# A change to a kernel

A Trainium2 kernel in raw Bass. Each change is traced through the code before it is run; then its result is given, and at the end why.

## The inputs

From the reference program:

~~~python
kernel_name = 'mk_adaln_d1_jaxref_r4_48d38d'
~~~

The reference program's inputs, by name, type and shape:

~~~text
L0_attn_x: float32 [4, 1024, 256]
L0_attn_w_qkv: float32 [768, 256]
L0_attn_b_qkv: float32 [768]
L0_attn_w_o: float32 [256, 256]
L0_attn_b_o: float32 [256]
L0_ffn_gate_weight: float32 [32, 256]
L0_ffn_e_score_correction_bias: float32 [32]
L0_ffn_experts_gate_up: float32 [32, 256, 256]
L0_ffn_experts_down: float32 [32, 256, 128]
L0_ffn_shared_gate_w: float32 [256, 256]
L0_ffn_shared_up_w: float32 [256, 256]
L0_ffn_shared_down_w: float32 [256, 256]
L0_c: float32 [4, 256]
L0_wmod: float32 [256, 1536]
~~~

## The kernel

This version passes the check below. Parts that the changes do not touch are left out, as marked.

~~~python
import itertools
from contextlib import ExitStack
import concourse.bass as bass
from concourse import mybir
from concourse.alu_op_type import AluOpType as ALU
ACT = mybir.ActivationFunctionType
F32 = mybir.dt.float32
BF16 = mybir.dt.bfloat16
I32 = mybir.dt.int32
AX = mybir.AxisListType
P = 128
B, S, D = 4, 1024, 256
H, HD = 16, 16
T = B * S
KC = D // P
CH = 512
TPC = CH // P
CPB = S // CH
# ... lines 19 to 22 left out
HALF = P // 2
TERMS = 3
QROWS = TERMS * HD
# ... lines 26 to 28 left out
E, TOPK = 32, 6
# ... lines 30 to 33 left out
ROUTED_SCALE = 2.5
WORD = 4
EBITS = 5
TILES = (T * TOPK - E) // P + E
CAP = T + P
LIST_ROWS = E * CAP + E * P
TARGET = D + E
ROW = D + 2 * E
RES_ROWS = T * TOPK + 2 * E * P
QH = S // 512
STEPS = QH * KT
RING = 3
AHEAD = 3
LAST = B * CPB - 1
WINDOW = 2 * STEPS
# ... lines 49 to 55 stand in the diff
FIRST_GUESS = 0x5F3759DF
ROUNDS = 3
CONSTS = 7 + WORD
VALS_LOADS = 2 * KC
QPART = S
GPART = 4 * QPART + KT * HG * 2 * HD
GU_PART = 10
# ... lines 63 to 65 left out
def wait(eng, sem, value):
    if not isinstance(value, int) or value > 0:
        eng.wait_ge(sem, value)
# ... lines 69 to 98 left out
def load_group(sp, env, b, g, first=0, end=LOADS):
    n = 0
    for r in range(TERMS):
        for q_or_k, (rows, parts) in enumerate((((env.qa, env.qb), Q_PART), ((env.ka, env.kb), K_PART))):
            for x in range(2):
                for to, part in zip(rows, parts):
# ... lines 105 to 114 left out
def projection_phase(nc, env):
    NCH = B * CPB
# ... lines 117 to 120 left out
    with ExitStack() as ctx:
        def sb(name, shape, dt):
            return ctx.enter_context(nc.sbuf_tensor(name, shape, dt))
# ... lines 124 to 131 left out
        xhat = sb("xhat", [P, 2, TPC, D], F32)
# ... lines 133 to 157 left out
        x_in, v_stored = ([env.sem(f"proj_{n}{u}") for u in range(CPB)] for n in ("x_in", "v_stored"))
# ... lines 159 to 167 left out
        def _(sp):
            def load(c, u):
                wait(sp, normed, c - 1)
# ... lines 171 to 181 left out
            def fetch_queries_keys(c):
                if c == CPB:
                    sp.wait_ge(env.key_ones, 2 * NG)
                    for j in range(QKT):
                        sp.wait_ge(qk_stored[j], 16 * CPB)
                    for u in range(CPB):
                        sp.wait_ge(v_stored[u], 16 * NG)
                load_group(sp, env, 0, 0, SHARE * (c - CPB), SHARE * (c - CPB + 1))
# ... lines 190 to 195 left out
            for c in range(NCH):
                if c + 2 < NCH:
                    load(c + 2, c % CPB)
                store(c, c // CPB, c % CPB)
                if c >= CPB:
# ... lines 201 to 203 left out
            for u in range(CPB):
                sp.wait_ge(v_stored[u], 16 * NG * B)
        @block.gpsimd
        def _(pool):
# ... lines 208 to 213 left out
            for h in range(NG):
                for x in range(2):
                    at = HALF * x + HALF // 2
                    wait(pool, env.key_ones, 2 * h + x)
# ... lines 218 to 226 left out
        def _(dve):
            LN_LINKS = 8
            def norm(c, b, u):
                chain = Chain(dve, ch, LN_LINKS * c)
                dve.wait_ge(x_in[u], 16 * (b + 1))
                for i in range(TPC):
                    ins = nc.vector.bn_stats(stats[:, u, i], xin[:, u, i])
                chain.link(ins)
# ... lines 235 to 237 left out
                wait(dve, turned, KC * (c - 1))
                for i in range(TPC):
                    ins = nc.vector.tensor_scalar(xhat[:, u, i], xin[:, u, i], mean[:, u, i:i + 1], rstd[:, u, i:i + 1],
                                                  ALU.subtract, ALU.mult)
                ins.then_inc(normed, 1)
# ... lines 243 to 269 left out
            def values(c, b, u):
                if isinstance(c, int) and c == 0:
                    dve.wait_ge(bv_in, 16)
                for n in range(2):
                    dve.wait_ge(v_done, 2 * c + n + 1)
                    if n == 0:
                        wait(dve, v_stored[u], 16 * NG * b)
# ... lines 277 to 280 left out
            def body(b, last):
                for u in range(CPB):
                    c = b * CPB + u
                    if not (last and u == CPB - 1):
# ... lines 285 to 298 left out
        def _(act):
# ... lines 300 to 302 left out
            def modulate(c, b, u):
                if isinstance(c, int) and c == 0:
                    act.wait_ge(chan_ok, 2)
                for k in range(KC):
                    act.wait_ge(turned, KC * c + k + 1)
                    if k == 0:
                        wait(act, v_done, 2 * (c - 1))
                    nc.scalar.activation(hT[:, u, k], psT[:, k], ACT.Identity, bias=env.modc[:, 0, k, bass.ds(b, 1)],
                                         scale=env.modc[:, 1, k, bass.ds(b, 1)]).then_inc(modulated, 1)
            def evacuate(c, j):
# ... lines 313 to 315 left out
                wait(act, qk_stored[j], 16 * c)
# ... lines 317 to 322 left out
            def body(b, last):
                for u in range(CPB):
                    c = b * CPB + u
                    if not (last and u == CPB - 1):
# ... lines 327 to 332 left out
                    if not (last and u == CPB - 1):
# ... lines 334 to 342 left out
        def _(pe):
            def turn(c, u):
                pe.wait_ge(normed, c + 1)
                wait(pe, modulated, KC * c)
                for k in range(KC):
                    for i in range(TPC):
                        mm = nc.tensor.transpose(psT[:, k, i * P:(i + 1) * P], xhat[:, u, i, k * P:(k + 1) * P],
                                                 env.ident[:])
                    mm.then_inc(turned, 1)
            def queries_keys(c, u):
                pe.wait_ge(modulated, KC * (c + 1))
                for j in range(QKT):
                    wait(pe, p0_ok, QKT * (c - 1) + j + 1)
# ... lines 356 to 379 left out
            def values(c, u):
                if isinstance(c, int) and c == 0:
                    pe.wait_ge(rows_ok, 1)
                for n in range(2):
                    wait(pe, v_ok, 2 * (c - 1) + n + 1)
# ... lines 385 to 389 left out
            def body(b, last):
                for u in range(CPB):
                    c = b * CPB + u
                    queries_keys(c, u)
                    if not (last and u == CPB - 1):
# ... lines 395 to 401 left out
class Ring:
    def __init__(self, pieces, total):
# ... lines 404 to 412 left out
        for step in range(STEPS * B * NG):
# ... lines 414 to 417 left out
            c, w = divmod(step, WINDOW)
            if c and w in HOSTED:
                take((c - 1, w))
def project_half(pe, env, c, half, to):
    if half == 0:
        pe.wait_ge(env.vals_ok, c + 1)
        pe.wait_ge(env.wo_ok, c // CPB + 1)
# ... lines 425 to 431 left out
def turn_half(pe, env, c, k, to):
    if k == 0:
        pe.wait_ge(env.h2_ok, c + 1)
    for i in range(TPC):
        mm = env.nc.tensor.transpose(to[:, i * P:(i + 1) * P], env.rows_of(c)[:, i, k * P:(k + 1) * P], env.ident[:])
# ... lines 437 to 455 left out
def turned_out(act, env, c, k, of):
    act.wait_ge(env.turned, KC * c + k + 1)
    if k == 0:
        wait(act, env.h2T_out, 16 * min(c, LAST - 1))
    env.nc.scalar.activation(env.h2T_of(c)[:, k], of, ACT.Copy).then_inc(env.h2T_ok, 1)
def half_scores(act, env, c, of):
    act.wait_ge(env.gated, c + 1)
    wait(act, env.sc_ok, c)
    env.nc.scalar.activation(env.bent[:], of[:, 0:TPC * E], ACT.Tanh, scale=0.5).then_inc(env.bent_ok, 1)
def route_part(dve, env, chain, c, d, of):
    v = env.nc.vector
    b = c // CPB
# ... lines 468 to 474 left out
    def largest(of, width, top=env.top):
        for i in range(TPC):
            ins = v.max(top[:, i], of[:, i, 0:width])
        return ins
    def strike(of, keys, left):
        for i in range(TPC):
            ins = v.match_replace(left[:, i], keys[:, i], of[:, i], STRUCK)
        return ins
    if c < LAST and (d == VALUES or 56 <= d < 70 or d in (100, 117)):
# ... lines 484 to 487 left out
    elif d in (48, 52):
# ... lines 489 to 491 left out
        pair = slice(half * TPC // 2, (half + 1) * TPC // 2)
        v.tensor_tensor(env.x2[:, TPC * c + 2 * half:TPC * c + 2 * half + 2], of.rearrange("p (i d) -> p i d", i=2),
                        env.xin[:, pair], ALU.add).then_inc(env.x2_ok, 1)
# ... lines 495 to 519 left out
    elif d == 59:
        ready()
        v.tensor_scalar(env.minus_half[:], env.var[:], -0.5, None, ALU.mult)
        then(v.tensor_scalar(env.guess[:], env.var[:].bitcast(I32), 1, None, ALU.arith_shift_right))
    elif d == 60:
        ready()
        then(v.tensor_scalar(env.rstd[:].bitcast(I32), env.guess[:], -1.0, float(FIRST_GUESS), ALU.mult, ALU.add))
# ... lines 527 to 543 left out
    elif d == 101 and c == LAST:
        dve.wait_ge(env.slot_read, LAST)
# ... lines 546 to 549 left out
    elif d == 102:
        if c == LAST:
# ... lines 552 to 556 left out
    elif d == 104:
        ready()
        then(v.tensor_copy(env.gkeys[:, :, 0:TOPG], env.top[:, :, 0:TOPG]))
# ... lines 560 to 573 left out
    elif d == 109:
        ready()
        then(v.tensor_copy(env.keys[:, :, 0:TOPK], env.top[:, :, 0:TOPK]))
# ... lines 577 to 582 left out
    elif d == 112:
        dve.wait_ge(env.sel_ok, c + 1)
        v.tensor_tensor_scan(env.rank[:].rearrange("p i e -> p (i e)"), env.ones[:, 0:TPC * E],
                             env.sel[:].rearrange("p i e -> p (i e)"), 0.0, ALU.mult, ALU.add)
        then(v.tensor_tensor(env.chosen[:], env.sc[:], env.sel[:], ALU.mult))
    elif d == 113:
        ready()
        then(v.tensor_reduce(env.wsum[:], env.chosen[:], AX.X, ALU.add))
    elif d == 114:
        ready()
        then(v.tensor_scalar(env.wsum[:], env.wsum[:], 1e-20, None, ALU.add))
    elif d == 115:
        ready()
        if c < LAST:
            v.reciprocal(env.wrec[:], env.wsum[:]).then_inc(env.wrec_ok, 1)
        else:
# ... lines 599 to 606 stand in the diff
    elif d == 116:
        dve.wait_ge(env.placed, c + 1)
        wait(dve, env.placed_read, c)
        then(v.tensor_tensor(env.slot[:], of[:, 0:TPC * E].rearrange("p (i e) -> p i e", i=TPC),
                             bc(env.following[:, c % 2].unsqueeze(1), TPC, E), ALU.add))
        v.tensor_tensor(env.following[:, (c + 1) % 2], of[:, TPC * E:(TPC + 1) * E], env.following[:, c % 2], ALU.add
                        ).then_inc(env.placed_read, 1)
    elif d == 118:
        ready()
        then(v.tensor_tensor(env.slot[:], env.slot[:], env.sel[:], ALU.mult))
    elif d == 119:
        ready()
        if c < LAST:
            wait(dve, env.slot_read, c)
            largest(env.slot, E, env.places).then_inc(env.slot_ok, 1)
        else:
# ... lines 623 to 629 stand in the diff
    HALF_PIECES = PIECES // QH
    COLS = HG * KT // QH
    PAIRS = HG // 2
    NGR = B * NG
    ALL = STEPS * NGR
    with ExitStack() as ctx:
        def sb(name, shape, dt):
            return ctx.enter_context(nc.sbuf_tensor(name, shape, dt))
# ... lines 638 to 642 left out
        spare_to = env.h2Ts[:, 0].rearrange("p k t -> p (k t)").bitcast(I32).rearrange("p (e f) -> p e f", e=E)
# ... lines 644 to 649 left out
        (scored, exp_ok, summed, piece_done, piece_read, max_ready, max_stored, max_there, o_read,
         o_stored, den_in, divided, inv_stored, ch) = (
            env.sem("att_" + n) for n in ("scored", "exp_ok", "summed", "piece_done", "piece_read",
                                          "max_ready", "max_stored", "max_there", "o_read", "o_stored", "den_in", "divided", "inv_stored", "chain"))
        env.inv_stored = inv_stored
        env.exp_ok, env.summed, env.piece_read, env.o_read, env.o_stored = exp_ok, summed, piece_read, o_read, o_stored
        loaded = env.loaded
        pads_built, spare_in, const_in = (env.sem("att_" + n) for n in ("pads_built", "spare_in", "const_in"))
        env.max_stored = max_stored
        env.const_in = const_in
        env.spare_in = spare_in
# ... lines 661 to 667 left out
        def chunk_at(step):
            c, w = divmod(step, WINDOW)
# ... lines 670 to 676 left out
        def _(sp):
# ... lines 678 to 713 left out
            def load_x(c):
                wait(sp, env.x2_ok, 2 * c)
                sp.dma_start(env.xin[:], x_d[c]).then_inc(env.x_in, 16)
            def load_values(c, to, of):
                b, u = divmod(c, CPB)
                for m in range(KC):
                    sp.dma_start(
                        to[:, m].rearrange("p (h a) -> p h a", h=H // CPB),
                        of[b, u * H // CPB:(u + 1) * H // CPB].rearrange("h (m r) d a -> m (r d) h a", m=KC)[m]
# ... lines 723 to 736 left out
            def finish_values(group):
# ... lines 738 to 740 left out
                if group % 2:
                    wait(sp, env.projected, 2 * c)
                    wait(sp, env.h2_ok, c)
                    load_values(c, env.vals, env.o_d)
                if group + 1 < NGR:
                    store_max(2 * group + 3)
                store_inverse(group)
                if group + 1 < NGR:
                    load_max(2 * group + 3)
# ... lines 750 to 761 stand in the diff
                    finish_values(group - 1)
                    b, g = divmod(group - 1, NG)
                    sp.wait_ge(summed, STEPS * group)
                    if b < B - 1:
                        load_group(sp, env, b + 1, g)
                    else:
                        load_gate_up(sp, env, GU_PART * g, GU_PART * (g + 1))
                if group % 2 and 0 <= c < LAST - 1:
# ... lines 770 to 777 stand in the diff
            for n in range(2):
                sp.wait_ge(env.h2T_out, 16 * (n + 1))
                sp.dma_start(env.h2Ts[:, n], env.h2T_d[n]).then_inc(env.h2T_in[n], 16)
            finish_values(NGR - 1)
        @block.gpsimd
        def _(pool):
# ... lines 784 to 786 left out
            g.memset(env.pad_row[:, 0:TARGET], 0.0).then_inc(pads_built, 1)
            g.iota(env.pad_row[:, TARGET:ROW].bitcast(I32), [[P, E]], base=T * TOPK, channel_multiplier=1
                   ).then_inc(pads_built, 1)
            g.iota(spare_to[:], [[P, E], [0, E]], base=T * TOPK + E * P, channel_multiplier=1).then_inc(pads_built, 1)
            g.memset(env.ones[:], 1.0).then_inc(env.consts, 1)
            g.iota(env.following[:, 0], [[CAP, E]], base=1, channel_multiplier=0, **floats).then_inc(env.consts, 1)
            g.iota(env.list_at[:], [[CAP, E]], base=1, channel_multiplier=0, **floats).then_inc(env.consts, 1)
            g.iota(env.pad_at[:], [[0, 1]], base=-1, channel_multiplier=1, **floats).then_inc(env.consts, 1)
            g.iota(env.tok6[:], [[TOPK * P - TOPK, TPC]], base=-1, channel_multiplier=TOPK, **floats).then_inc(env.consts, 1)
# ... lines 796 to 809 left out
            def inverse_deviations(c):
# ... lines 811 to 820 left out
                g.tensor_scalar(env.rstd[:].bitcast(I32), env.var[:].bitcast(I32), -0.5, float(FIRST_GUESS), ALU.mult,
# ... lines 822 to 828 left out
            def scale_out(b):
                pool.wait_ge(env.projected, 2 * CPB * b)
# ... lines 831 to 835 left out
                pool.wait_ge(env.bent_ok, c + 1)
                g.tensor_scalar(env.sc[:].rearrange("p i e -> p (i e)"), env.bent[:], 0.5, 0.5, ALU.mult, ALU.add
                                ).then_inc(env.sc_ok, 1)
                pool.wait_ge(env.sc_ok, c + 1)
                g.tensor_tensor(env.sfc[:], env.sc[:], env.ebias[:].unsqueeze(1).to_broadcast([P, TPC, E]), ALU.add
                                ).then_inc(env.sfc_ok, 1)
# ... lines 842 to 884 stand in the diff
            steps = Chain(dve, env.dve_chain)
            env.steps = steps
            v = nc.vector
            def piece_maximum(group, n):
                dve.wait_ge(piece_done, PIECES * group + n + 1)
                x, h, qh, qt, kh = piece_at(n)
                v.tensor_reduce(piece_max[:, qh, (x * PAIRS + h) * KT // QH + qt, kh:kh + 1], bank_of("piece", PIECES * group + n),
                                AX.X, ALU.max, negate=True).then_inc(piece_read, 1)
            def finish(k):
# ... lines 894 to 897 left out
                wait(dve, max_stored, 4 * 16 * k)
                v.transpose(neg_max_t[:], neg_max[:]).then_inc(max_ready, 1)
            def divide(group):
                dve.wait_ge(den_in, 16 * (group + 1))
                wait(dve, inv_stored, 16 * group)
# ... lines 903 to 931 left out
        def _(act):
            def copy_out(group, qh):
                act.wait_ge(summed, STEPS * group + KT * (qh + 1))
                if qh == 0:
                    wait(act, o_stored, 16 * 2 * HG * group)
                nc.scalar.activation(o_sb[:, :, qh * 32:(qh + 1) * 32], psO[:].rearrange("p (a r) -> p r a", r=HD),
                                     ACT.Copy).then_inc(o_read, 1)
            def beside(step, pair):
                c, w = chunk_at(step)
                if c >= 0 and pair == 1 and w in (TURN, TURN + 1):
                    turned_out(act, env, c, w - TURN, bank_of(c, w))
                if c >= 0 and pair == 1 and w == GATE:
                    half_scores(act, env, c, bank_of(c, w))
            for step in range(ALL):
                for pair in range(2):
                    act.wait_ge(scored, 2 * step + pair + 1)
                    if pair == 0:
                        wait(act, summed, step - 1)
                    nc.scalar.activation(probs[:, step % 2, 2 * pair:2 * pair + 2], psE[:, pair], ACT.Exp,
                                         scale=HD ** -0.5).then_inc(exp_ok, 1)
                    beside(step, pair)
# ... lines 953 to 959 left out
        def _(pe):
# ... lines 961 to 975 left out
            def piece(group, n):
# ... lines 977 to 980 left out
                rows = slice(HALF * x, HALF * x + QROWS)
                qt += qh * KT // QH
                nc.tensor.matmul(bank_of(*user), qa[g][rows, h, qt * P:(qt + 1) * P],
                                 ka[g][rows, h, kh * 512:(kh + 1) * 512], start=True, stop=True
                                 ).then_inc(piece_done, 1)
            def scores(step, g, s, pair):
                wait(pe, exp_ok, 2 * (step - 1) + pair + 1)
                qh, kt = s // KT, s % KT
                for q, k, rows in ((qa, ka, QROWS + 1), (qb, kb, QROWS)):
                    for x in (0, 1) if pair == 0 else (1, 0):
                        part = slice(HALF * x, HALF * x + rows)
                        mm = nc.tensor.matmul(psE[:, pair, x], k[g][part, pair, kt * P:(kt + 1) * P],
                                              q[g][part, pair, qh * 512:(qh + 1) * 512], start=(q is qa),
                                              stop=(q is qb))
                mm.then_inc(scored, 1)
            def weighted_values(step):
# ... lines 997 to 999 left out
                if kt == 0:
                    wait(pe, o_read, QH * group + qh)
                for h in range(HG):
                    x, pair = divmod(h, PAIRS)
                    mm = nc.tensor.matmul(psO[32 * h:32 * h + 32], va[g][:, kt, 32 * h:32 * h + 32],
                                          probs[:, s % 2, 2 * pair + x], start=(kt == 0), stop=(kt == KT - 1))
                mm.then_inc(summed, 1)
# ... lines 1007 to 1040 left out
                    piece(to, first + 2)
                    piece(to, first + 3)
                route_products(step)
            weighted_values(ALL - 1)
def load_gate_up(sp, env, first, end):
    sp.dma_start(env.gu_w[:, first:end], env.guT[first:end].rearrange("e (k p) n -> p e k n", p=P)).then_inc(env.gu_in, 16)
def scatter_chunk(nc, env, c, first=0, end=TPC * TOPK):
# ... lines 1048 to 1054 stand in the diff
    BANKS = 3
    ORDER = (LAST - 1, *range(LAST - 1), LAST)
    SP_PADS = 22
    ACT_PADS = 4
    STEPS_ALL = STEPS * B * NG
    with ExitStack() as ctx:
        def sb(name, shape, dt=F32):
            return ctx.enter_context(nc.sbuf_tensor(name, shape, dt))
# ... lines 1063 to 1068 left out
        table = sb("table", [P, 2, 2], I32)
        total, need_f, need_cum = (sb(n, [P, E]) for n in ("total", "need_f", "need_cum"))
        need_i = sb("need_i", [P, E], I32)
# ... lines 1072 to 1080 left out
        env.y_read, env.table_ok = y_read, table_ok
        def turned_of(n):
            c = ORDER[n]
            return env.h2T_of(c) if c >= LAST - 1 else h2Ts[:, (n - 1) % 2]
        def batch_number(n):
            return sum(ORDER[i] // CPB != ORDER[i - 1] // CPB for i in range(1, n + 1))
# ... lines 1087 to 1090 left out
        def pad(eng, e):
            end = eng.value_load(env.pad_slot[0:1, e:e + 1], min_val=0, max_val=LIST_ROWS - P)
            eng.dma_start(env.lists[bass.ds(end, P)], env.pad_row[:]).then_inc(env.pads_out, 16)
        @block.sync
        def _(sp):
            sp.wait_ge(env.spare_in, 16 * (E + 1))
            sp.wait_ge(env.vals_in, 16 * VALS_LOADS * (LAST + 1))
# ... lines 1098 to 1105 left out
        def _(pool):
            pool.wait_ge(env.routed, 1)
            scatter_chunk(nc, env, LAST)
        @block.scalar
        def _(act):
# ... lines 1111 to 1115 left out
            def gate_shared(n, m):
                act.wait_ge(gu_done, 2 * (SC * n + m) + 1)
                if m == 0:
                    wait(act, y_done, n - 1)
# ... lines 1120 to 1123 left out
            act.wait_ge(env.h2T_out, 16 * (LAST - 1))
            fetch(3)
            gate_shared(2, 0)
            for k in range(KC):
                turned_out(act, env, LAST, k, psT[:, k])
# ... lines 1129 to 1131 left out
            half_scores(act, env, LAST, psGP[:])
# ... lines 1133 to 1147 left out
        def _(dve):
# ... lines 1149 to 1154 left out
            def scale_shared(k):
# ... lines 1156 to 1158 left out
                v.tensor_tensor(env.wsd_g[k % 2][:], env.wsd[:], bc(env.modb[:, ORDER[n] // CPB, 3].unsqueeze(1), KC, D),
# ... lines 1160 to 1165 left out
            def add_shared(n):
                c = ORDER[n]
                dve.wait_ge(y_done, n + 1)
                x2 = env.x2[:, TPC * c:TPC * (c + 1)]
                v.tensor_tensor(x2, psX[:], x2, ALU.add).then_inc(y_read, 1)
            def part(d, of=None):
                route_part(dve, env, steps, LAST, d, of)
            def normalise():
                dve.wait_ge(env.inverted, 1)
                for i in range(TPC):
                    ins = v.tensor_scalar(env.xhat[:, i], env.x2[:, TPC * LAST + i], env.mean[:, i:i + 1],
                                          env.rstd[:, i:i + 1], ALU.subtract, ALU.mult)
                link(ins)
                link(v.tensor_tensor(env.xhat[:], env.xhat[:], bc(env.modb[:, B - 1, 2].unsqueeze(1), TPC, D), ALU.mult))
                v.tensor_tensor(env.last_rows[:, :, 0:D], env.xhat[:], bc(env.modb[:, B - 1, 1].unsqueeze(1), TPC, D),
                                ALU.add).then_inc(env.h2_ok, 1)
            scale_shared(0)
            for m in range(SC):
# ... lines 1184 to 1206 left out
            dve.wait_ge(env.placed_read, LAST + 1)
# ... lines 1208 to 1226 left out
            link(v.tensor_scalar(tile_c[:], tile_e[:, :, WORD - 1], float(CAP), None, ALU.mult))
# ... lines 1228 to 1238 left out
            add_shared(LAST)
        @block.tensor
        def _(pe):
            t_ = nc.tensor
            def shared_in(n, m, side):
                c = ORDER[n]
                if m == 0 and side == 0 and c < LAST - 1:
                    pe.wait_ge(h2T_in[(n - 1) % 2], 16 * ((n + 1) // 2))
                if m == 0 and side == 0 and c == LAST:
                    pe.wait_ge(env.h2T_ok, KC * (LAST + 1))
# ... lines 1249 to 1256 left out
            def shared_out(n):
                pe.wait_ge(wsd_ok, batch_number(n) + 1)
                pe.wait_ge(a_ok, SC * (n + 1))
                wait(pe, y_read, n)
# ... lines 1261 to 1273 left out
            pe.wait_ge(env.placed_read, LAST)
            shared_out(0)
            rest_in(1)
            for half in range(2):
                project_half(pe, env, LAST, half, psT[:, half])
# ... lines 1279 to 1282 left out
            for k in range(KC):
                turn_half(pe, env, LAST, k, psT[:, k])
# ... lines 1285 to 1287 left out
            gate(pe, env, LAST, psGP[:])
# ... lines 1289 to 1291 left out
            pe.wait_ge(env.bent_ok, LAST + 1)
            place(pe, env, LAST, psGP[:])
# ... lines 1294 to 1298 left out
            shared_out(LAST)
def expert_phase(nc, env, block):
    DEEP = 8
    STEPS = TILES + 3
    with ExitStack() as ctx:
        def sb(name, shape, dt=F32):
            return ctx.enter_context(nc.sbuf_tensor(name, shape, dt))
        gu_w = env.gu_w
        down_w = env.down_w
        place = env.wo_g[0:1].rearrange("o k d -> o (k d)").bitcast(I32).rearrange("o (t n) -> o t n", n=2)
        rows = [(env.rows if u < TPC else env.last_rows)[:, u % TPC] for u in range(DEEP)]
# ... lines 1310 to 1316 stand in the diff
        (place_in, x_done, x_ok, dest_ok, gu_done, silu_ok, act_ok, a_done, a_ok, y_done, y_ok,
         marked, released) = (env.sem("ex_" + n) for n in (
            "place_in", "x_done", "x_ok", "dest_ok", "gu_done", "silu_ok", "act_ok", "a_done", "a_ok",
            "y_done", "y_ok", "marked", "released"))
        rows_in, scattered = ([env.sem(f"ex_{n}{u}") for u in range(DEEP)] for n in ("rows_in", "scattered"))
        env.landed = scattered
        def over_steps(eng, body):
            for s in range(DEEP):
                body(s, s)
            with eng.Fori(1, TILES // DEEP) as i:
                for u in range(DEEP):
                    body(DEEP * i + u, u)
            for s in range(TILES // DEEP * DEEP, STEPS):
                body(s, s % DEEP)
        def exists(t):
            return not isinstance(t, int) or 0 <= t < TILES
        def experts(eng, carried=False):
            words = {}
            over = eng.alloc_register("word_over") if carried else None
            def expert(t, u, back):
                k, n = divmod(u - back + WORD - 1, WORD)
                if isinstance(t, int):
                    key = (t - u) // DEEP, k
# ... lines 1340 to 1343 left out
                elif carried and k == DEEP // WORD and key[0] in ("round", 0):
                    eng.reg_load(over, place[0:1, bass.ds(t - u + WORD * k, 1), 1])
# ... lines 1346 to 1348 left out
                else:
                    words[key] = eng.value_load(place[0:1, bass.ds(t - u + WORD * k, 1), 1], min_val=0,
# ... lines 1351 to 1354 left out
        def _(sp):
# ... lines 1356 to 1359 left out
            def body(t, u):
                if exists(t):
                    row = sp.value_load(place[0:1, bass.ds(t, 1), 0], min_val=0, max_val=LIST_ROWS - P)
                    wait(sp, x_done, t - DEEP + 1)
                    wait(sp, dest_ok, t - DEEP + 1)
                    sp.dma_start(rows[u], env.lists[bass.ds(row, P)]).then_inc(rows_in[u], 16)
            over_steps(sp, body)
        @block.tensor
        def _(pe):
            expert = experts(pe, carried=True)
            def body(t, u):
                if u == 0 and exists(t - 1):
                    expert(t, u, 1)
                if exists(t):
                    wait_rows(pe, t, u)
                    wait(pe, x_ok, t - 1)
                    for k in range(KC):
                        mm = nc.tensor.transpose(psX[:, u % 2, k * P:(k + 1) * P], rows[u][:, k * P:(k + 1) * P],
                                                 env.ident[:])
                    mm.then_inc(x_done, 1)
                if exists(t - 1):
# ... lines 1381 to 1383 left out
                    wait(pe, act_ok, t - 2)
                    for k in range(KC):
                        mm = nc.tensor.matmul(psGU[:, n, 0:2 * INTER], xT[:, n, k * P:(k + 1) * P],
                                              gu_w[:, bass.ds(e, 1), k].rearrange("p o n -> p (o n)"),
                                              start=(k == 0), stop=(k == KC - 1))
                    mm.then_inc(gu_done, 1)
                    if u + 1 < DEEP and exists(t):
                        expert(t + 1, u + 1, 1)
                if exists(t - 2):
                    pe.wait_ge(act_ok, t - 1)
                    wait(pe, a_ok, t - 3)
                    nc.tensor.transpose(psA[:, u % 2, 0:P], act_e[:, u % 2], env.ident[:]).then_inc(a_done, 1)
                if exists(t - 3):
# ... lines 1397 to 1399 left out
                    wait(pe, y_ok, t - 4)
                    nc.tensor.matmul(psY[:, n, 0:D], actT[:, n], down_w[:, bass.ds(e, 1)].rearrange("p o n -> p (o n)"),
                                     start=True, stop=True).then_inc(y_done, 1)
            def wait_rows(eng, t, u):
                eng.wait_ge(rows_in[u], 16 * (t // DEEP + 1) if isinstance(t, int) else (t - u) * (16 // DEEP) + 16)
# ... lines 1405 to 1407 left out
            pe.wait_ge(env.y_read, LAST + 1)
            over_steps(pe, body)
        @block.scalar
        def _(act):
            def body(t, u):
                if exists(t):
                    act.wait_ge(x_done, t + 1)
                    wait(act, gu_done, t - 1)
                    nc.scalar.activation(xT[:, u % 2], psX[:, u % 2, 0:D], ACT.Copy).then_inc(x_ok, 1)
                if exists(t - 1):
                    n = (u + 1) % 2
                    act.wait_ge(gu_done, t)
                    wait(act, act_ok, t - 2)
# ... lines 1421 to 1423 left out
        def _(dve):
            expert = experts(dve)
            def body(t, u):
                if exists(t - 2):
                    dve.wait_ge(a_done, t - 1)
                    wait(dve, y_done, t - 4)
                    nc.vector.tensor_copy(actT[:, u % 2], psA[:, u % 2, 0:P]).then_inc(a_ok, 1)
                if exists(t - 1):
                    n = (u + 1) % 2
                    dve.wait_ge(silu_ok, t)
                    wait(dve, a_done, t - 3 + 1)
                    nc.vector.tensor_tensor(act_e[:, n], psGU[:, n, INTER:2 * INTER], silu[:, n],
                                            ALU.mult).then_inc(act_ok, 1)
                if exists(t):
                    e = expert(t, u, 0)
                    dve.wait_ge(x_done, t + 1)
                    wait_round(dve, scattered[u], t, u)
                    both = rows[u][:, D:ROW].rearrange("p (k e) -> p k e", k=2)
                    nc.vector.tensor_copy(pair[:, u].unsqueeze(2), both[:, :, bass.ds(e, 1)].bitcast(I32)
                                          ).then_inc(dest_ok, 1)
                if exists(t - 3):
                    dve.wait_ge(y_done, t - 2)
                    n = (u - 3) % DEEP
                    dve.wait_ge(dest_ok, t - 2)
                    nc.vector.tensor_scalar(y[:, n], psY[:, (u + 1) % 2, 0:D], pair[:, n, 0:1].bitcast(F32), None,
                                            ALU.mult).then_inc(y_ok, 1)
            def wait_round(eng, sem, t, u):
                wait(eng, sem, 16 * (t // DEEP) if isinstance(t, int) else (t - u) * (16 // DEEP))
# ... lines 1452 to 1454 left out
        def _(pool):
            def body(t, u):
                if exists(t - 3):
                    n = (u - 3) % DEEP
                    pool.wait_ge(y_ok, t - 2)
                    pool.sem_inc(released, 1)
                    nc.gpsimd.indirect_dma_start(
                        env.results[:, :], bass.IndirectOffsetOnAxis(ap=pair[:, n, 1:2], axis=0), y[:, n], None
                        ).then_inc(scattered[n], 16)
            for u in range(CPB):
                pool.wait_ge(env.scattered[u], 16 * B * TPC * TOPK)
# ... lines 1466 to 1468 left out
def combine_phase(nc, env, block):
# ... lines 1470 to 1472 left out
    with ExitStack() as ctx:
        def sb(name, shape, dt=F32):
            return ctx.enter_context(nc.sbuf_tensor(name, shape, dt))
        most = BUFS * WIDE * TOPK * D
        six = env.wide[:, 0:most].rearrange("p (n i j d) -> p n i j d", n=BUFS, i=WIDE, j=TOPK)
# ... lines 1478 to 1480 left out
        results = env.results[0:T * TOPK].rearrange("(c i p j) d -> c p i j d", i=WIDE, p=P, j=TOPK)
        out = env.out.rearrange("(c i p) d -> c p i d", i=WIDE, p=P)
        @block.sync
        def _(sp):
            for u, landed in enumerate(env.landed):
                sp.wait_ge(landed, 16 * ((TILES - u + len(env.landed) - 1) // len(env.landed)))
            for c in range(NCH):
                u = c % BUFS
                wait(sp, added, c - BUFS + 1)
# ... lines 1490 to 1499 left out
        def _(dve):
            chain = Chain(dve, ch)
            v = nc.vector
            half = TOPK // 2
            for c in range(NCH):
                u, b = c % BUFS, c * WIDE * P // S
                dve.wait_ge(six_in[u], 16 * (c // BUFS + 1))
                chain.link(v.tensor_tensor(six[:, u, :, 0:half], six[:, u, :, 0:half], six[:, u, :, half:TOPK], ALU.add))
# ... lines 1508 to 1511 left out
                wait(dve, stored[u], 16 * (c // BUFS))
                v.tensor_tensor(result[:, u], six[:, u, :, 0], env.x2[:, WIDE * c:WIDE * (c + 1)], ALU.add
                                ).then_inc(added, 1)
def declare(nc, env, ctx):
    def sb(name, shape, dt):
        return ctx.enter_context(nc.sbuf_tensor(name, shape, dt))
    def dram(name, shape, dt):
        return nc.dram_tensor(name, shape, dt).ap()
    env.sem = lambda name: ctx.enter_context(nc.semaphore(name))
    env.wide = sb("wide", [P, E * KC * 2 * INTER + E * D], F32)
    env.qa, env.qb, env.ka, env.kb = ([env.wide[:, GPART * g + QPART * n:GPART * g + QPART * (n + 1)].bitcast(BF16)
                                       .rearrange("p (h t) -> p h t", h=HG // 2) for g in range(NG)] for n in range(4))
    env.va = [env.wide[:, GPART * g + 4 * QPART:GPART * (g + 1)].rearrange("p (k n) -> p k n", k=KT) for g in range(NG)]
    env.loaded = [env.sem(f"loaded{g}") for g in range(NG)]
    env.key_ones = env.sem("key_ones")
    env.ident = sb("ident", [P, P], F32)
    env.modc = sb("modc", [P, 2, KC, B], F32)
    env.modb = sb("modb", [P, B, 4, D], F32)
    env.mod_d = dram("modulation", (B, 4 * D), F32)
    env.qk_parts = dram("qk_parts", (2, 3, B, KC, P, S), BF16)
    env.v_d = dram("v_values", (B, NG, P, KT, HG * 2 * HD), F32)
    env.max_d = dram("maxima", (HG * KT, P // 32, 32), BF16)
    env.o_d = dram("o_sums", (B, H, HD, HD, S // HD), F32)
    env.inv_d = dram("inverse_sums", (B, H, HD, HD, S // HD), F32)
    env.den_d = dram("sums", (B, NG, HG, HD, S // HD), F32)
    env.h2T_d = dram("turned", (LAST - 1, P, KC, CH), F32)
    env.lists = dram("lists", (LIST_ROWS, ROW), F32)
    env.table_d = dram("tile_table", (2 * P, 2), I32)
    env.results = dram("results", (RES_ROWS, D), F32)
def declare_projection(nc, env, ctx):
    env.wqkv = ctx.enter_context(nc.sbuf_tensor("wqkv", [P, 3, KC, D], F32))
    env.bqk = ctx.enter_context(nc.sbuf_tensor("bqk", [P, 2, KC], F32))
    env.bv_bc = ctx.enter_context(nc.sbuf_tensor("bv_bc", [P, D], F32))
def declare_routing(nc, env, ctx):
    def sb(name, shape, dt=F32):
        return ctx.enter_context(nc.sbuf_tensor(name, shape, dt))
    for_sb = {"wo": [P, KC, D], "wsd": [P, KC, D], "bo_bc": [P, D], "gate_w": [P, KC, E], "ebias": [P, E],
              "wsg": [P, KC, 2 * SHARED], "pad_row": [P, ROW]}
    env.wo, env.wsd, env.bo_bc, env.gate_w, env.ebias, env.wsg, env.pad_row = (
        sb(name, shape) for name, shape in for_sb.items())
    env.nc = nc
    env.x2 = sb("x2", [P, T // P, D])
# ... lines 1554 to 1560 stand in the diff
    env.bo_g = sb("bo_g", [P, D])
    env.vals_inv = sb("vals_inv", [P, 2, KC, CH])
    env.vals, env.inv = env.vals_inv[:, 0], env.vals_inv[:, 1]
    env.h2T = sb("h2T", [P, KC, CH])
    env.h2Ts = sb("h2Ts", [P, 2, KC, CH])
    env.act_s = sb("act_s", [P, SHARED // P, CH])
    env.h2T_in = [env.sem(f"rt_h2T_in{u}") for u in range(2)]
    env.xin = sb("xin2", [P, TPC, D])
    env.xhat = env.vals.rearrange("p k n -> p (k n)").rearrange("p (i d) -> p i d", i=TPC)
    env.stats = sb("stats2", [P, TPC, 6])
    env.mean, env.diff, env.var, env.minus_half, env.rstd, env.newton, env.wsum, env.wrec, env.tok6 = (
        sb(n, [P, TPC]) for n in ("mean2", "diff2", "var2", "minus_half", "rstd2", "newton2", "wsum", "wrec", "tok6"))
    env.guess = sb("guess", [P, TPC], I32)
    env.sc, env.sfc, env.chosen, env.rank = (sb(n, [P, TPC, E]) for n in ("sc", "sfc", "chosen", "rank"))
    env.slot = env.sfc
    env.bent = sb("bent", [P, TPC * E])
    env.masked, env.unmasked = (sb(n, [P, TPC, E + KEYS - TOPK]) for n in ("masked", "unmasked"))
    env.gmax, env.gleft = (sb(n, [P, TPC, GROUPS + KEYS - TOPG]) for n in ("gmax", "gleft"))
    env.gmask, env.top, env.gkeys, env.keys, env.places = (
        sb(n, [P, TPC, KEYS]) for n in ("gmask", "top", "gkeys", "keys", "places"))
    env.sel = sb("sel", [P, TPC, E], BF16)
    env.following = sb("following", [P, 2, E])
    env.list_at, env.ones_e = (sb(n, [P, E]) for n in ("list_at", "ones_e"))
    env.pad_at = sb("pad_at", [P, 1])
    env.before, env.ones = (sb(n, [P, P], BF16) for n in ("before", "ones"))
    env.tile_no = sb("tile_no", [P, 2, WORD])
    env.shift_w = sb("shift_w", [P, WORD])
    env.scattered = [env.sem(f"scattered{u}") for u in range(CPB)]
    (env.vals_in, env.vals_ok, env.wo_ok, env.bo_ok, env.x_in, env.biased, env.projected, env.x2_ok, env.stats_ok,
     env.inverted, env.h2_ok, env.turned, env.h2T_ok, env.h2T_out, env.gated, env.bent_ok, env.sc_ok, env.sel_ok,
     env.placed, env.placed_read, env.routed, env.consts, env.zeroed, env.pool_chain, env.dve_chain, env.gu_in,
     env.down_in, env.pads_known, env.pads_out, env.table_out, env.sfc_ok, env.wrec_ok, env.slot_ok, env.slot_read) = (
        env.sem("rt_" + n) for n in (
        "vals_in", "vals_ok", "wo_ok", "bo_ok", "x_in", "biased", "projected", "x2_ok", "stats_ok", "inverted",
        "h2_ok", "turned", "h2T_ok", "h2T_out", "gated", "bent_ok", "sc_ok", "sel_ok", "placed", "placed_read",
# ... lines 1596 to 1602 stand in the diff
    declare(nc, env, ctx)
    with ExitStack() as projection_ctx:
        declare_projection(nc, env, projection_ctx)
        projection_phase(nc, env)
    with ExitStack() as routing_ctx, nc.Block(no_gpsimd_drain=True) as block:
        declare_routing(nc, env, routing_ctx)
        attention_phase(nc, env, block)
# ... lines 1610 to 1614 left out
def layout(given):
# ... lines 1616 to 1619 left out
    arrays = {
# ... lines 1621 to 1630 left out
        "wsgT": np.concatenate([given["L0_ffn_shared_gate_w"].T, given["L0_ffn_shared_up_w"].T], axis=1),
# ... lines 1632 to 1644 left out
    env = Env()
    env.x, env.cT, env.wmod, env.wqkvT = aps["x"], aps["cT"], aps["wmod"], aps["wqkvT"]
    env.bqk_d, env.bv_d, env.woT, env.bo_d = aps["bqk_d"], aps["bv_d"], aps["woT"], aps["bo_d"]
    env.gateT, env.ebias_d, env.wsgT, env.wsdT = aps["gateT"], aps["ebias_d"], aps["wsgT"], aps["wsdT"]
    env.guT, env.downT = aps["guT"], aps["downT"]
    env.out = nc.dram_tensor("out_0_dram", (T, D), F32, kind="ExternalOutput").ap()
# ... lines 1651 to 1654 left out
~~~

## The check

Each version is built for the chip and then run in the instruction-level simulator with its race detector on. The run must end, and the outputs must be finite and agree with the reference within bounds. A version can fail by a data race, a semaphore race, a deadlock, NaN or inf, wrong values, a read of memory that it has not written, or a refusal by the build. The simulator fills memory that was never written with NaN and refuses most reads of bytes that still belong to an earlier tile.

## Change 1, to the kernel above

~~~diff
--- before.py
+++ after.py
@@ -49,7 +49,7 @@
 DIVIDE = 5
 VALUES = 38
 PROJECT, TURN, GATE, PLACE = 11, 21, 23, 28
-SPLIT = 20
+PORTIONS = (0, 11, 15, 19, 24)
 KEYS = 8
 LOWEST = -3.0e38
 STRUCK = -3.2e38
@@ -599,8 +599,7 @@
             then(v.reciprocal(env.wrec[:], env.wsum[:]))
     elif d == 117:
         ready()
-        if c:
-            dve.wait_ge(env.scattered[(c - 1) % CPB], 16 * TPC * TOPK * ((c - 1) // CPB + 1))
+        dve.wait_ge(env.scattered[c % CPB], 16 * TPC * TOPK * (c // CPB))
         v.scalar_tensor_tensor(out=env.rows_of(c)[:, :, D:TARGET], in0=env.chosen[:], scalar=ROUTED_SCALE,
                                in1=bc(env.wrec[:].unsqueeze(2), TPC, E), op0=ALU.mult, op1=ALU.mult)
         v.tensor_tensor(env.rows_of(c)[:, :, TARGET:ROW].bitcast(I32), env.rank[:], bc(env.tok6[:].unsqueeze(2), TPC, E), ALU.add)
@@ -623,7 +622,7 @@
             then(largest(env.slot, E))
     elif d == 120 and c == LAST:
         ready()
-        v.tensor_scalar(env.slot6[:], env.top[:, :, 0:TOPK], -1.0, None, ALU.add).then_inc(env.routed, 1)
+        v.tensor_scalar(env.slot6_of(c), env.top[:, :, 0:TOPK], -1.0, None, ALU.add).then_inc(env.routed, 1)
         then(v.tensor_scalar(env.tok6[:], env.tok6[:], float(TOPK * CH), None, ALU.add))
 def attention_phase(nc, env, block):
     PIECES = HG * (S // P) * 2
@@ -750,12 +749,6 @@
                 if group % 2:
                     sp.wait_ge(inv_stored, 16 * 2 * (c + 1))
                     load_values(c, env.inv, env.inv_d)
-            def store_spare():
-                sp.wait_ge(pads_built, 3)
-                spare = env.lists[E * CAP:LIST_ROWS].rearrange("(k p) n -> p k n", p=P)
-                for k in range(E):
-                    sp.dma_start(spare[:, k, 0:TARGET], env.pad_row[:, 0:TARGET]).then_inc(spare_in, 16)
-                sp.dma_start(spare[:, :, TARGET:ROW], spare_to[:].bitcast(F32)).then_inc(spare_in, 16)
             for group in range(NGR):
                 c = group // 2 - 1
                 if group:
@@ -770,8 +763,6 @@
                     store_turned(c)
                 if group + 1 < NGR:
                     put_max(2 * (group + 1))
-                if group == 0:
-                    store_spare()
                 if group % 2 == 0 and c >= 0:
                     load_x(c + 1)
             sp.wait_ge(spare_in, 16 * (E + 1))
@@ -842,43 +833,59 @@
             def weights_and_places(c):
                 pool.wait_ge(env.wrec_ok, c + 1)
                 for i in range(TPC):
-                    g.tensor_scalar(env.rows[:, i, D:TARGET], env.chosen[:, i], env.wrec[:, i:i + 1], ROUTED_SCALE,
+                    g.tensor_scalar(env.rows_of(c)[:, i, D:TARGET], env.chosen[:, i], env.wrec[:, i:i + 1], ROUTED_SCALE,
                                     ALU.mult, ALU.mult)
                 for i in range(TPC):
-                    ins = g.tensor_scalar(env.rows[:, i, TARGET:ROW].bitcast(I32), env.rank[:, i], env.tok6[:, i:i + 1],
+                    ins = g.tensor_scalar(env.rows_of(c)[:, i, TARGET:ROW].bitcast(I32), env.rank[:, i], env.tok6[:, i:i + 1],
                                           None, ALU.add)
                 chain.link(ins)
                 chain.link(g.tensor_scalar(env.tok6[:], env.tok6[:], float(TOPK * CH), None, ALU.add))
                 pool.wait_ge(env.slot_ok, c + 1)
-                g.tensor_scalar(env.slot6[:], env.places[:, :, 0:TOPK], -1.0, None, ALU.add).then_inc(env.slot_read, 1)
+                g.tensor_scalar(env.slot6_of(c), env.places[:, :, 0:TOPK], -1.0, None, ALU.add).then_inc(env.slot_read, 1)
                 pool.wait_ge(env.slot_read, c + 1)
             def normalise(c):
                 b = c // CPB
-                if c:
-                    pool.wait_ge(env.scattered[(c - 1) % CPB], 16 * TPC * TOPK * ((c - 1) // CPB + 1))
+                wait(pool, env.scattered[c % CPB], 16 * TPC * TOPK * (c // CPB))
                 for i in range(TPC):
                     ins = g.tensor_scalar(env.xhat[:, i], env.x2[:, TPC * c + i], env.mean[:, i:i + 1],
                                           env.rstd[:, i:i + 1], ALU.subtract, ALU.mult)
                 chain.link(ins)
                 chain.link(g.tensor_tensor(env.xhat[:], env.xhat[:],
                                            env.modb[:, b, 2].unsqueeze(1).to_broadcast([P, TPC, D]), ALU.mult))
-                g.tensor_tensor(env.rows[:, :, 0:D], env.xhat[:],
+                g.tensor_tensor(env.rows_of(c)[:, :, 0:D], env.xhat[:],
                                 env.modb[:, b, 1].unsqueeze(1).to_broadcast([P, TPC, D]), ALU.add).then_inc(env.h2_ok, 1)
+            def scatter_portion(c, n):
+                if c >= 0:
+                    scatter_chunk(nc, env, c, PORTIONS[n], PORTIONS[n + 1])
+            def scatter_step_by_step(c):
+                for n in range(PORTIONS[0], PORTIONS[1]):
+                    pool.wait_ge(summed, WINDOW * (c + 2) - 1 + n)
+                    scatter_chunk(nc, env, c, n, n + 1)
+            pool.wait_ge(pads_built, 3)
             pool.wait_ge(env.const_in, 16 * 6)
             scale_out(0)
             add_bias(0)
+            spare = env.lists[E * CAP:LIST_ROWS].rearrange("(k p) n -> p k n", p=P)
+            for k in range(E):
+                pool.wait_ge(summed, k + 1)
+                pool.dma_start(spare[:, k, 0:TARGET], env.pad_row[:, 0:TARGET]).then_inc(spare_in, 16)
+            pool.dma_start(spare[:, :, TARGET:ROW], spare_to[:].bitcast(F32)).then_inc(spare_in, 16)
             for c in range(LAST):
                 multiply_values(c)
-                if c:
-                    scatter_chunk(nc, env, c - 1, SPLIT)
+                scatter_portion(c - 1, 1)
                 inverse_deviations(c)
                 normalise(c)
                 if c % CPB:
                     scale_out((c + 1) // CPB)
                 add_bias(c + 1)
+                scatter_portion(c - 1, 2)
                 scores(c)
+                scatter_portion(c - 1, 3)
                 weights_and_places(c)
-                scatter_chunk(nc, env, c, 0, SPLIT if c < LAST - 1 else TPC * TOPK)
+                if c < LAST - 1:
+                    scatter_step_by_step(c)
+                else:
+                    scatter_chunk(nc, env, c)
         @block.vector
         def _(dve):
             chain = Chain(dve, ch)
@@ -1048,7 +1055,7 @@
     for n in range(first, end):
         i, j = divmod(n, TOPK)
         nc.gpsimd.indirect_dma_start(
-            env.lists[:, :], bass.IndirectOffsetOnAxis(ap=env.slot6[:, i, j:j + 1], axis=0),
+            env.lists[:, :], bass.IndirectOffsetOnAxis(ap=env.slot6_of(c)[:, i, j:j + 1], axis=0),
             env.rows_of(c)[:, i, :], None).then_inc(env.scattered[c % CPB], 16)
 def closing_phase(nc, env, block):
     SC = SHARED // P
@@ -1310,7 +1317,7 @@
         xT = sb("ex_xT", [P, 2, D])
         silu, act_e, actT = (sb(n, [P, 2, INTER]) for n in ("ex_silu", "ex_act", "ex_actT"))
         y = env.vals_inv[:].rearrange("p n k t -> p (n k t)").rearrange("p (n d) -> p n d", n=DEEP)
-        pair = sb("ex_pair", [P, DEEP, 2], I32)
+        pair = env.places[:, 0:2].rearrange("p i k -> p (i k)").bitcast(I32).rearrange("p (u n) -> p u n", n=2)
         mark = env.lists_mark
         psX, psGU, psA, psY = (ctx.enter_context(nc.psum_tensor(n, [P, 2, 512], F32)) for n in (
             "ex_psX", "ex_psGU", "ex_psA", "ex_psY"))
@@ -1554,7 +1561,7 @@
     env.gu_w = env.wide[:, 0:E * KC * 2 * INTER].rearrange("p (e k n) -> p e k n", e=E, k=KC)
     env.down_w = env.wide[:, E * KC * 2 * INTER:].rearrange("p (e n) -> p e n", e=E)
     env.rows, env.last_rows = (sb(n, [P, TPC, ROW]) for n in ("rows", "last_rows"))
-    env.slot6 = sb("slot6", [P, TPC, TOPK], I32)
+    env.slot6 = sb("slot6", [P, 2, TPC, TOPK], I32)
     env.pad_slot = sb("pad_slot", [P, E], I32)
     env.lists_mark = sb("lists_mark", [P, 2])
     env.wo_g = sb("wo_g", [P, KC, D])
@@ -1596,7 +1603,8 @@
         "routed", "consts", "zeroed", "pool_chain", "dve_chain", "gu_in", "down_in", "pads_known", "pads_out",
         "table_out", "sfc_ok", "wrec_ok", "slot_ok", "slot_read"))
     env.h2T_of = lambda c: env.h2T[:] if c < LAST else env.xin[:].rearrange("p i d -> p (i d)").rearrange("p (k t) -> p k t", k=KC)
-    env.rows_of = lambda c: env.rows if c < LAST else env.last_rows
+    env.rows_of = lambda c: env.last_rows if c % 2 else env.rows
+    env.slot6_of = lambda c: env.slot6[:, c % 2]
 def declare_closing(nc, env, ctx):
     env.wsd_g = [env.wo, ctx.enter_context(nc.sbuf_tensor("wsd_g", [P, KC, D], F32))]
 def build(nc, env, ctx):
~~~

### Trace

1. The diff in order.
 - `SPLIT` becomes `PORTIONS = (0, 11, 15, 19, 24)`.
 - Branch `d == 117` now waits on `scattered[c % CPB]` for `384 * (c // CPB)`.
 - Branch `d == 120` writes `slot6_of(c)`.
 - `store_spare` leaves the SP queue, and its DMAs move to Pool, paced by `summed`.
 - Pool's `weights_and_places` and `normalise` use `rows_of(c)` and `slot6_of(c)`, and the `normalise` wait changes.
 - Scatters are cut into portions; the first eleven are paced by `summed`.
 - `pair` becomes a view of `env.places`.
 - `slot6` gains a factor of 2 (+96 B per partition).
 - `rows_of` becomes `last_rows` for odd `c`, `rows` for even `c`.

2. PORTIONS coverage. Chunk c < 6 issues n = 0..10 in `scatter_step_by_step(c)`, then 11..14, 15..18 and 19..23 in iteration c+1. Chunk 6 issues all 24 at once. Each chunk gives 24 * 16 = 384 increments. Pool's final wait of `16 * B * TPC * TOPK` = 1536 per semaphore matches four chunks per parity.

3. Pool's buffer reuse. Does `normalise(c)` wait long enough? c=0 and c=1 wait for 0, which `wait` skips. c=2 waits `scattered[0] >= 384`: chunk 0, whose last portion was issued in iteration 1. c=6 waits `scattered[0] >= 1152`: chunks 0, 2 and 4. Chunk c's own increments come only after this wait, so the count cannot be met by another chunk. `weights_and_places(c)` follows on Pool, so `slot6[:, c % 2]` and columns D:ROW are covered by that line too.

4. Pacing deadlock? STEPS = 16, WINDOW = 32, ALL = 256. `scatter_step_by_step(0)` ends at `summed >= 73`; c=5 ends at 32*7-1+10 = 233, below 256. The next need for Pool is `vals_ok` 2, which `project_half` waits for at window step 11; with chunk 1's window at 64, that is step 75. A `summed` of 73 needs steps 0..72 and part of step 73, and nothing printed makes those wait for Pool's next multiplication. The pacing stays ahead of the need, though `route_products` and `chunk_at` are partly left out.

5. The moved spare DMAs. The removed block carried one wait, `pads_built` 3; Pool now has `pool.wait_ge(pads_built, 3)` before them. Waits run `summed` 1..32, inside groups 0 and 1, before chunk 0's window. Increments are 33 * 16, equal to `sp.wait_ge(spare_in, 16 * (E + 1))`. `spare_to` lives in `h2Ts[:, 0]`, which SP refills only after that wait. These are plain same-dtype SBUF to DRAM copies, legal from Pool. The last one has 128 * 32 runs, so about 256 per engine. The destination starts at row `E * CAP`, apart from the list regions.

6. `pair`. `env.places` is [P, 4, 8] fp32; `[:, 0:2]` is 16 contiguous words, seen as 8 by 2 int32. That equals the old shape [P, 8, 2]. The bytes were last read by Pool's `slot6_of(6)` line, which increments `slot_read`; the Vector engine waits `slot_read` for LAST = 7 at `d == 101`. The LAST chunk takes its largest slots in `env.top`. Each `pair[:, u]` is written by `tensor_copy` before `y` or the scatter reads it, with `dest_ok` between for `y`, and `y_ok` reaching Pool. Overwrites wait through `wait_round` on `scattered[u]`. The view holds.

7. Space. Attention grows by 96 B; the expert phase by 96 - 64 = 32 B. The total cannot be formed from the printed lines.

8. The routing of LAST on the Vector engine. At `d == 117`, c = 7, the wait is `scattered[1] >= 384 * 3`, so chunks 1, 3 and 5 have landed. It guards `last_rows[:, :, D:ROW]` and, further on, `slot6[:, 1]` at `d == 120`. Those two writes are sound. Chunk 6 reads `rows` and `slot6[:, 0]`, which LAST does not touch.

9. The other writer of `last_rows`. The closing phase's `normalise()` begins `dve.wait_ge(env.inverted, 1)` and ends `v.tensor_tensor(env.last_rows[:, :, 0:D], ...).then_inc(env.h2_ok, 1)`. Before the change only LAST used `last_rows`, so no earlier reader existed. Now chunk 5 uses it: `env.rows_of(c)[:, i, :]` is the source of 24 indirect DMAs, the last thirteen issued during Pool's iteration 6. What orders those reads before this write?

10. Candidates, one by one.
 - `d == 117` comes after `h2_ok`: scores, selection and `chosen` of LAST all derive from the rows that `normalise()` produces, so its wait is too late.
 - Pool's `normalise(6)` waits `scattered[0]`, the other parity. Pool never waits `scattered[1] >= 1152` before its final wait, since there is no `normalise(7)` on Pool.
 - `slot_read` 7 at `d == 101` is also later, and only shows Pool has issued chunk 5's DMAs, not that they finished.
 - PE's `placed_read` LAST before the LAST projection follows the Vector engine's placement of chunk 6; it does not carry the completion of chunk 5's DMAs.
 - `x_in`, `projected` and `h2T_out` stem from other DMAs and engines. The Trainium skill's DMA page says that completion is the semaphore's full count and that sharing a queue does not order DMAs, so nothing issued later stands in for it.

11. Could left-out lines close it? The source of `inverted` and the closing Vector lines are hidden, but the diff does not touch them, and the old code had no cause to await chunk 5 there beyond Pool's old wait in `normalise(6)`. That old wait, `scattered[(c - 1) % CPB]` with c = 6, was `scattered[1] >= 1152`: exactly chunk 5's completion, and it ran ahead of chunk 6's `h2_ok`. The change replaced it with the other parity, so the edge has gone.

12. Remaining places. `turn_half(7)` reads `last_rows`, as written by `normalise()`. Expert `rows[u]` still maps both buffers; SP's opening waits there are left out. The spare and the slot operands are legal. In value terms chunk 5's DMAs probably finish long before the closing write, so numbers would likely agree.

13. Weighing. One unordered pair stands: chunk 5's indirect DMA reads of `last_rows[:, :, 0:D]` against the closing `normalise()` write. It is a write-after-read with no semaphore path on the printed lines, present on every schedule for a detector that follows ordering. Deadlock and space remain small residual risks. The forecast is a data race.

Verdict before the run: it fails with a data race (chance of passing: 21 in 100).

### Result

The version failed with a data race.

~~~text
RaceCondition: Single-core race (core 0)
WRITE(last_rows) without proper synchronization with prior op READ(last_rows) that updates scattered1 to 864, but this WRITE only waited on scattered1 >= 768. The prior op is SDMA packets on SWDGE queue 0 (qPoolDynamic) engines 0,1,2,3,4,5,6,7,8,9,10,11,12,13,14,15 (#160 on engine 0).
Prior Instruction I-3149 :  PL DMACopy out=[dt.float32@lists_set:[[320, 139264], [1, 320]]] in=[dt.float32@last_rows_set:[[1280, 128], [1, 320]], dt.int32@slot6_set+29:[[48, 128], [1, 1]], R[Pool_last_index_3147]] queue=qPoolDynamic mode=Copy oob_is_err=True cce_op=AluOpType.bypass single_packet=False ant_dge_precooked=False  update:S[scattered1]+=16
Current Instruction I-14418 : DVE TensorTensor wait:S[rt_chain]>=2 out=[dt.float32@last_rows_set:[[1280, 128], [320, 4], [1, 256]]] in=[dt.float32@vals_inv_set:[[2048, 128], [1, 1024]], dt.float32@modb_set+3328:[[4096, 128], [0, 4], [1, 256]]] op=AluOpType.add  update:S[rt_h2_ok]++1
  Fi
~~~

## Trying a fix

Steps 9 to 11 found this. `slot6_set+29` is 24 + 5, so the READ is chunk 5's portion n = 5 and 864 is 768 + 6 * 16. The WRITE's 768 matches the threshold of Pool's `normalise(5)`; chunk 5 needs 1152. The message is cut at "Fi".

~~~diff
--- before.py
+++ after.py
@@ -1180,4 +1180,5 @@
             def normalise():
                 dve.wait_ge(env.inverted, 1)
+                dve.wait_ge(env.scattered[LAST % CPB], 16 * TPC * TOPK * (LAST // CPB))
                 for i in range(TPC):
                     ins = v.tensor_scalar(env.xhat[:, i], env.x2[:, TPC * LAST + i], env.mean[:, i:i + 1],
~~~

The Vector engine waits for `scattered[1] >= 1152`, the sum of chunks 1, 3 and 5, before it writes `last_rows`. Pool issues chunk 5's last portion in iteration 6, before `weights_and_places(6)`, so a deadlock is unlikely. LAST's own increments follow `routed`, hence this wait, and cannot fill the count. Space is unchanged. The main risk is a fault that this race hid, in the left-out expert waits or the `pair` view. Chance of passing: 85 in 100.

The patched version passed the check.

The READ is the single scatter n = 5, which belongs to chunk 5's first portion, n = 0..10; it is not a portion of its own. The run confirms that awaiting `scattered[1] >= 1152` closes the race and that no second fault shows in the simulator; it was not run on a chip. The patch cures the fault and keeps all of the change. Its wait stands before the `xhat` loop, so it gives up overlap of that loop with chunk 5's scatters; directly before the `last_rows` write would do. The equal wait at `d == 117` is now redundant.

## Why change 1 failed

The rule is that a compute engine's write over a DMA's source must be ordered after all of that DMA's reads, and the DMA's full completion count gives that order; the Trainium skill's DMA page likewise gives the full completion count as the ordering. Before the change, `env.rows if c < LAST else env.last_rows` kept `last_rows` for the last chunk alone, so the closing write had no earlier DMA reader to await. A chip has no such order either, so a late DMA would send overwritten rows; how often that would happen was not measured.

The trace in hindsight. The forecast was right. Step 9 decided it, by asking what orders chunk 5's DMA reads before the closing write; steps 10 and 11 ruled out the substitutes and found the lost edge, and their conclusions hold. The reason that closes step 10, that nothing issued later stands in for chunk 5's count, is too strong for reads: within one ring a later packet's write comes after an earlier packet's read, so the full count of a later DMA that used every one of those rings would also show that chunk 5's reads were done. No printed line awaits such a count before the closing write. The recount agrees: 24 * 16 = 384 per chunk, 1536 per semaphore, pacing waits from 63 to 73 for chunk 0 and up to 233 for chunk 5.

Step 11 leaned on unseen lines for what precedes `inverted`; the message settles that the missing count was not awaited there. The patched version settles the open doubts of steps 4 and 7 on pacing and space for the simulator and the build, and bears out steps 5 and 6 on the spare DMAs and `pair`.

To carry over. When a buffer reserved for the last chunk joins an alternating pair, list every writer of it, including those in a later phase on another engine, and check that each compute engine's write that comes after the newly added DMA readers is ordered after their reads, as by their full completion count, awaited by that engine or by one that it has itself waited for.
